# Layer norm, top-query attention and two-expert routed feed-forward network

A Trainium2 kernel in raw Bass, and a series of changes to it. Each change is traced through the code, then its result is given.

The stages `prepare`, `project`, `attend` and `experts` hold raw engine programs whose order across engines comes from counted semaphores. In `project`, 32 batches pass through vector moments, a scalar normalisation, tensor-engine transposes and matmuls into the two-slot `ps_pr` and `ps_k`, and a scalar copy into `k.qvg` and `k.k_t` with squared norms beside it. The sync queue stores the normalised rows, loads and stores expert weights by pairs of batches, and fills `rows_b_dram` and the first 12 tiles of `rows_a_dram`, DRAM lists of 39 tiles each, with unused entries; the scalar queue fills tiles 12 to 39 of `rows_a_dram`. In `attend`, the GpSimd queue scatters each token's rows into both lists after waiting for `b_inited` and `a_inited`. In `experts`, the lists are read tile by tile, pushed through the expert weights and scattered, in the first pass to `partial_dram` and in the second to the output.

## The inputs

The reference program's inputs, by name, type and shape:

~~~text
L0_attn_x: float32 [32, 256, 128]
L0_attn_Wq: float32 [128, 128]
L0_attn_bq: float32 [128]
L0_attn_Wk: float32 [128, 128]
L0_attn_bk: float32 [128]
L0_attn_Wv: float32 [128, 128]
L0_attn_bv: float32 [128]
L0_attn_Wo: float32 [128, 128]
L0_attn_bo: float32 [128]
L0_ffn_centroids: float32 [8, 128]
L0_ffn_Wp: float32 [128, 128]
L0_ffn_bp: float32 [128]
L0_ffn_W1: float32 [8, 128, 512]
L0_ffn_b1: float32 [8, 512]
L0_ffn_W2: float32 [8, 512, 128]
L0_ffn_b2: float32 [8, 128]
~~~

## The kernel

This version passes the check below. Parts that the changes do not touch are left out, as marked.

~~~python
import concourse.bass as bass
from concourse import mybir
from contextlib import ExitStack
import math
F32 = mybir.dt.float32
F32R = mybir.dt.float32r
BF16 = mybir.dt.bfloat16
I32 = mybir.dt.int32
U32 = mybir.dt.uint32
ALU = mybir.AluOpType
ACT = mybir.ActivationFunctionType
AX = mybir.AxisListType
P = 128
B, T, D = 32, 256, 128
H, HD = 16, 8
TOP_Q = min(int(5 * math.log(T)), T)
E, F = 8, 512
LN_EPS, EPS, MAX_NORM, MAX_SQ = 1e-5, 1e-7, 0.95, 0.99
TC = T // P
NT = B * TC
NTOK = B * T
HG = 4
NG = H // HG
SL = HG * TOP_Q
NS = H * TOP_Q
GB = P // H
QB = B // GB
FC = F // P
SPANS = ((0, 9), (9, 19), (19, B))
SN = SPANS[-1][0] * TC
TILE = 256
FULL = NTOK // TILE
LT = FULL + E - 1
LIST = LT * TILE
BW = D + 2
AW = BW + D
NOWHERE = 1 << 20
B_INITS = tuple((5 * n, min(5 * n + 5, LT)) for n in range(8))
A_INITS = tuple((3 * n, 3 * n + 3) for n in range(4))
A_LATE = tuple((12 + 5 * n, min(17 + 5 * n, LT)) for n in range(6))
SCALE = HD ** -0.5
BC = 8
WM = 4 * F + BC
WSLOTS = 3
SLOT_TILES = LT // WSLOTS
assert LT % WSLOTS == 0
BIG = 1e30
TINY = 1e-30
G0 = 2 * D
X0 = G0 + E
NP = X0 + D
KEEP = X0
BO0 = NP
NBR = NP + D
NB1 = E * (FC + 1)
assert B == E * FC
class Chain:
    def __init__(self, eng, sem):
        self.eng, self.sem, self.n = eng, sem, 0
    def __call__(self, ins):
        self.n += 1
        ins.then_inc(self.sem, 1)
        self.eng.wait_ge(self.sem, self.n)
class Nth:
    def __init__(self, it, off, size, count):
        self.it, self.off, self.size, self.count = it, off, size, count
        self.n = it * size + off
        self.known = isinstance(it, int)
    def plus(self, m):
        return Nth(self.it, self.off + m, self.size, self.count)
    @property
    def exists(self):
        return not self.known or 0 <= self.n < self.count
    def mod(self, m):
        assert self.size % m == 0
        return self.off % m
    def after(self, lag):
        return not self.known or self.n >= lag
    def upto(self, lag=0, each=1, part=None, ring=1):
        off = self.off - lag
        within = each if part is None else part + 1
        return self.it * (self.size // ring * each) + (off // ring * each + within)
class Space:
    def __init__(self, nc, stack, stage):
        self.nc, self.stack, self.stage = nc, stack, stage
    def sb(self, name, shape, dt=F32):
        return self.stack.enter_context(self.nc.sbuf_tensor(f"{self.stage}_{name}", shape, dt))
    def ps(self, name, shape, dt=F32):
        return self.stack.enter_context(self.nc.psum_tensor(f"{self.stage}_{name}", shape, dt))
    def sem(self, name):
        return self.stack.enter_context(self.nc.semaphore(f"{self.stage}_{name}"))
def ds(start, size):
    return bass.ds(start, size)
def prepare(nc, k, early, a):
    with ExitStack() as stack:
# ... lines 96 to 133 left out
        def _(sp):
            for dst, src in loads:
                sp.dma_start(dst, src).then_inc(loaded, 16)
            for j in range(2):
                early.load(sp, Nth(0, j, 2, B // 2))
            sp.wait_ge(loaded, 16 * len(loads))
            sp.wait_ge(parts_ready, 1)
            for j in range(3):
                sp.dma_start(k.bias3[j:j + 1, :], parts[:, j, :]).then_inc(parts_moved, 16)
            sp.wait_ge(parts_moved, 48)
        @block.gpsimd
# ... lines 145 to 186 left out
        def _(v):
            chain = Chain(v, chain_v)
            v.wait_ge(loaded, 16 * len(loads))
            chain(v.tensor_tensor(cent_sq[:, :], cent[:, :], cent[:, :], ALU.mult))
            chain(v.tensor_reduce(cn[:, 0:1], cent_sq[:, :], AX.X, ALU.add))
# ... lines 192 to 215 left out
        def _(pe):
            pe.wait_ge(consts, 1)
            pe.wait_ge(loaded, 16 * len(loads))
            pe.wait_ge(cproj_ready, 1)
            pe.transpose(ps_wt[:, :], k.w_proj[:, X0:NP], k.ident[:, :])
# ... lines 221 to 224 left out
            pe.matmul(ps_m[:, 1, :], ones_f[:, :], c_tsq[:, :], start=True, stop=True)
            pe.matmul(ps_m[0:1, 2, :], k.b_cols[:, 1:2], c_t[:, :], start=True, stop=True).then_inc(products, 1)
class Early:
    def __init__(self, nc, s, a):
        self.x_in = s.sb("x_in", [P, 2, 2, TC, D])
        self.x_loaded = [s.sem(f"x_loaded{i}") for i in range(2)]
        self.x_d = a["x"].rearrange("(w b) (c p) d -> p w (b c) d", p=P, b=2)
    def load(self, eng, pair):
        i = pair.mod(2)
        eng.dma_start(self.x_in[:, i, :, :, :].rearrange("p b c d -> p (b c) d"),
                      self.x_d[:, ds(pair.n, 1), :, :].rearrange("p w c d -> p (w c) d")).then_inc(self.x_loaded[i], 16)
class Ahead:
    RX, RB, READY = 4, 6, 2
    def __init__(self, nc, k, s, a):
        self.idx_row = s.sb("idx_row", [P, 2, NS])
        self.x_in = s.sb("x_again", [P, self.RX, TC, D])
        self.row_b = s.sb("row_b", [P, self.RB, TC, BW])
        self.idx_loaded = [s.sem(f"idx_loaded{i}") for i in range(2)]
        self.x_loaded = [s.sem(f"x_loaded{i}") for i in range(self.RX)]
        self.b_loaded = [s.sem(f"b_loaded{i}") for i in range(self.RB)]
        self.x_d = a["x"].rearrange("b (c p) d -> p b c d", p=P)
        self.xn_d = k.xn_dram[:, :].rearrange("(b c p) d -> p b c d", p=P, c=TC)
        self.idx_d = k.idx_dram[:, :].rearrange("(b h) r -> b (h r)", h=H)
    def load_idx(self, eng, b):
        eng.dma_start(self.idx_row[:, b % 2, :], self.idx_d[b:b + 1, :].to_broadcast([P, NS])
                      ).then_inc(self.idx_loaded[b % 2], 16)
    def load_x(self, eng, b):
        eng.dma_start(self.x_in[:, b % self.RX, :, :], self.x_d[:, b:b + 1, :, :].rearrange("p b c d -> p (b c) d")
                      ).then_inc(self.x_loaded[b % self.RX], 16)
    def load_b(self, eng, b):
        eng.dma_start(self.row_b[:, b % self.RB, :, 0:D], self.xn_d[:, b:b + 1, :, :].rearrange("p b c d -> p (b c) d")
                      ).then_inc(self.b_loaded[b % self.RB], 16)
def project(nc, k, early, ahead, a):
    XR = 4
    RANKS, CHOICES, LAG = 11, 14, 5
    GN = max(e - b for b, e in SPANS) * TC
    with ExitStack() as stack:
        s = Space(nc, stack, "project")
        xn = s.sb("xn", [P, XR, TC, D])
        xn_t = s.sb("xn_t", [P, 2, T])
        stats = s.sb("stats", [P, 2, TC, 6])
        mv = s.sb("mv", [P, XR, TC, 2])
        squares = s.sb("squares", [P, B + LAG, 2, TC])
        roots = s.sb("roots", [P, B + LAG, 2, TC])
        shift = s.sb("shift", [P, XR, TC])
        minus_mean = s.sb("minus_mean", [P, XR, TC])
        sq = s.sb("sq", [P, 2, TC, D])
        w_raw = s.sb("w_raw", [P, 2, 2, 2 * P])
        w_split = s.sb("w_split", [P, 2, 2, 2, 2 * P], F32R)
        q_norm = s.sb("q_norm", [P, TC, B, H])
# ... lines 275 to 296 left out
        own_spot = run
        steps_up = s.sb("steps_up", [P, 2, E, NT])
        zeros = s.sb("zeros", [P, E])
        total = s.sb("total", [P, 2, E])
        tiles_i = s.sb("tiles_i", [P, 2, E], I32)
        tiles_f = s.sb("tiles_f", [P, 2, E])
        ends = s.sb("ends", [P, 2, E])
        ps_xt = s.ps("ps_xt", [P, 2, T])
        ps_pr = [s.ps(f"ps_pr{i}", [P, TC, 512]) for i in range(2)]
        ps_k = [s.ps(f"ps_k{i}", [P, T]) for i in range(2)]
        ps_late = s.ps("ps_late", [P, 512])
        ps_qn, ps_idx = ps_late[:, 0:T], ps_late[:, T:T + P]
        ps_rank, ps_cnt = [ps_pr[j][:, 0, :] for j in range(2)], [ps_pr[j][:, 1, :] for j in range(2)]
        xn_stored, w_loaded, w_stored = ([s.sem(f"{n}{i}") for i in range(2)] for n in ("xn_stored", "w_loaded", "w_stored"))
        (bias_stored, w_hi_made, w_made, stats_made, aggregated, var_ready, rstd_ready, xn_made, x_tposed, xt_copied,
         projected, kept) = (s.sem(n) for n in (
            "bias_stored", "w_hi_made", "w_made", "stats_made", "aggregated", "var_ready", "rstd_ready", "xn_made",
            "x_tposed", "xt_copied", "projected", "kept"))
        (shift_made, squared, summed, qn_tposed, qn_copied, topped, idx_stored, idx_loaded, idx_tposed, measured, chosen, ranked,
         place_links, rad_links, rad_made, root_made) = (s.sem(n) for n in (
            "shift_made", "squared", "summed", "qn_tposed", "qn_copied", "topped", "idx_stored", "idx_loaded", "idx_tposed", "measured", "chosen",
            "ranked", "place_links", "rad_links", "rad_made", "root_made"))
        block = stack.enter_context(nc.Block())
        x_in, x_loaded = early.x_in, early.x_loaded
        xn_d = k.xn_dram[:, :].rearrange("(w c p) d -> p w c d", p=P, c=2 * TC)
        w1_d = a["W1"].rearrange("e d (u c f) -> d e u c f", u=2, c=2)
        w2_d = a["W2"].rearrange("e (u c f) d -> f e u c d", u=2, c=2)
# ... lines 324 to 326 left out
        assert B // 2 == E * 2 and FC == 4
        first, last_batch = Nth(0, 0, B, B), Nth(0, B - 1, B, B)
        def pair_of(b):
            return Nth(0, b.off // 2, B // 2, B // 2)
        def batches(step):
            for off in range(B):
                step(Nth(0, off, B, B))
        def phase(b, lag):
            return (b.n - lag) // GB, (b.n - lag) % GB
        def own(g):
            return slice(SPANS[g][0] * TC, SPANS[g][1] * TC)
        def width(g):
            return (SPANS[g][1] - SPANS[g][0]) * TC
        b_unused, a_unused = (tile[:, :, :].rearrange("p h c -> p (h c)") for tile in (k.unused_b, k.unused_a))
        def init_tiles(eng, list_d, tile, t0, t1, inited):
            eng.dma_start(list_d[t0 * TILE:t1 * TILE, :].rearrange("(t p h) c -> p t (h c)", p=P, h=2),
                          tile.unsqueeze(1).to_broadcast([P, t1 - t0, tile.shape[1]])).then_inc(inited, 16)
        def over_experts(ap):
            return ap.unsqueeze(2).to_broadcast([P, ap.shape[1], E])
        def over_tokens(ap, n):
            return ap.unsqueeze(1).to_broadcast([P, n, E])
        @block.sync
        def _(sp):
            def load_w(w):
                i = w.mod(2)
                if w.after(2):
                    sp.wait_ge(w_made, w.upto(lag=2))
                for n, w_d in enumerate((w1_d, w2_d)):
                    sp.dma_start(w_raw[:, i, n, :].rearrange("p (c f) -> p c f", c=2),
                                 w_d[:, w.off // 2, w.mod(2), :, :]).then_inc(w_loaded[i], 16)
            def store_w(w):
                i = w.mod(2)
                sp.wait_ge(w_made, w.upto())
                sp.dma_start(ws_d[:, w.off // 2, :, w.mod(2), :],
                             w_split[:, i, :, :, :].rearrange("p n a m -> p (n a) m").bitcast(F32)).then_inc(w_stored[i], 16)
            def store_idx(g):
                sp.wait_ge(topped, (g + 1) * (RANKS + 1))
                sp.dma_start(idx_of[:, g, :], idx_f[:, g, :]).then_inc(idx_stored, 16)
            def load_idx(g):
                sp.wait_ge(idx_stored, 16 * (g + 1))
                sp.dma_start(idx_rows[g * 32:(g + 1) * 32, :], idx_quads[g * 32:(g + 1) * 32, :]).then_inc(idx_loaded, 16)
            sp.dma_start(k.w_dram[:, 4 * F:WM].rearrange("(e p) m -> p e m", p=P), k.expert_bias[:, :, :]).then_inc(bias_stored, 16)
            load_w(pair_of(first))
            def step(w):
                i = w.mod(2)
                sp.wait_ge(xn_made, w.upto(each=2))
                sp.dma_start(xn_d[:, ds(w.n, 1), :, :].rearrange("p w c d -> p (w c) d"),
                             xn[:, 2 * i:2 * i + 2, :, :].rearrange("p b c d -> p (b c) d")).then_inc(xn_stored[i], 16)
                if w.plus(2).exists:
                    early.load(sp, w.plus(2))
                if w.after(1):
                    store_w(w.plus(-1))
                if w.plus(1).exists:
                    load_w(w.plus(1))
                for n, (t0, t1) in enumerate(B_INITS):
                    if w.n == n:
                        init_tiles(sp, k.rows_b_dram, b_unused, t0, t1, k.b_inited)
                if w.n == 9:
                    init_tiles(sp, k.partial_dram, k.zero_rows, FULL, LT, k.partial_inited)
                for n, (t0, t1) in enumerate(A_INITS):
                    if w.n == 12 + n:
                        init_tiles(sp, k.rows_a_dram, a_unused, t0, t1, k.a_inited)
                g, at = w.n // 4 - 2, w.n % 4
                if g >= 0 and at == 2:
                    store_idx(g)
                if g >= 0 and at == 3:
                    load_idx(g)
            for off in range(B // 2):
                step(Nth(0, off, B // 2, B // 2))
            store_w(pair_of(last_batch))
            store_idx(2)
            load_idx(2)
# ... lines 399 to 414 left out
        def _(g_):
# ... lines 416 to 458 left out
            def step(b):
                root(b.n + 3)
                if b.mod(2) == 0:
                    w = pair_of(b)
                    i = w.mod(2)
                    g_.wait_ge(w_hi_made, w.upto())
                    if w.after(2):
                        g_.wait_ge(w_stored[i], w.upto(lag=2, each=16, ring=2))
                    g_.tensor_tensor(w_split[:, i, :, 1, :], w_raw[:, i, :, :], w_split[:, i, :, 0, :].bitcast(F32), ALU.subtract
                                     ).then_inc(w_made, 1)
                for g, (_, b1) in enumerate(SPANS):
                    if 0 <= b.n - b1 - 2 < 6:
                        measure(g, b.n - b1 - 2)
# ... lines 472 to 474 left out
            for part in range(6):
                measure(len(SPANS) - 1, part)
            g_.wait_ge(rad_made, 1)
            g_.tensor_tensor(k.root[:, :, 0:SN], k.rad[:, :, 0:SN], k.pow_half[:, 0:2 * SN].rearrange("p (s n) -> p s n", s=2),
# ... lines 479 to 485 left out
        def _(v):
            def moments(b, between, after):
                i, x = b.mod(2), b.mod(XR)
                if b.after(XR):
                    v.wait_ge(xn_made, b.upto(lag=XR))
                v.wait_ge(x_loaded[x // 2], pair_of(b).upto(each=16, ring=2))
                for c in range(TC):
                    last = v.bn_stats(stats[:, i, c, :], x_in[:, x // 2, x % 2, c, :])
                last.then_inc(stats_made, 1)
                between()
                v.wait_ge(stats_made, b.upto())
                for c in range(TC):
                    last = v.bn_aggr(mv[:, x, c, :], stats[:, i, c, :])
                last.then_inc(aggregated, 1)
                after()
                v.wait_ge(aggregated, b.upto())
                v.tensor_scalar(minus_mean[:, x, :], mv[:, x, :, 0], -1.0, None, ALU.mult)
                v.tensor_scalar(squares[:, b.n, 0, :], mv[:, x, :, 1], LN_EPS, None, ALU.add).then_inc(var_ready, 1)
            def sums(b):
                v.wait_ge(kept, b.upto())
                v.tensor_scalar(squares[:, b.n + LAG, 1, :], norm_sq[:, b.n * TC:(b.n + 1) * TC], EPS * EPS, None, ALU.max
                                ).then_inc(squared, 1)
                v.tensor_reduce(q_norm[:, :, ds(b.n, 1), :].rearrange("p c b h -> p (c b) h"),
                                k.q_of(b).rearrange("p c (h d) -> p c h d", d=HD), AX.X, ALU.add, apply_absolute_value=True
                                ).then_inc(summed, 1)
            def rank(g, n):
                i, r = g % 2, n // 3 * 8
                if n == 0:
                    v.wait_ge(qn_copied, g + 1)
                if g + n:
# ... lines 516 to 525 left out
            def choose(g, n):
                i, sl, w = g % 2, own(g), width(g)
                m = (n - 3) % 6
                j = (n - 3) // 6
                d, c = dist[:, 0:w, :], code[:, 0:w, :]
                if n == 0:
                    v.wait_ge(measured, 1 + (g + 1) * 12)
                if g + n:
                    v.wait_ge(chosen, g * CHOICES + n)
                if n == 0:
                    last = v.reciprocal(denom[:, i, 0:w, :], denom[:, i, 0:w, :])
                elif n == 1:
                    last = v.tensor_tensor(d, denom[:, i, 0:w, :], diff[:, i, 0:w, :], ALU.mult)
                elif n == 2:
                    last = v.tensor_scalar(d, d, 1.0, 1.0 + EPS, ALU.add, ALU.max)
                elif m == 0:
                    last = v.tensor_reduce(k.arg[:, j, sl], d, AX.X, ALU.min)
                elif m == 1:
                    last = v.tensor_tensor(c, d, over_experts(k.arg[:, j, sl]), ALU.is_equal)
                elif m == 2:
                    last = v.scalar_tensor_tensor(c, c, -float(E), over_tokens(k.expert_id[:, :], w), ALU.mult, ALU.add)
                elif m == 3:
                    last = v.tensor_reduce(best[:, 0:w], c, AX.X, ALU.min)
                elif m == 4:
                    last = v.tensor_tensor(hot[:, j, sl, :], c, over_experts(best[:, 0:w]), ALU.is_equal)
                else:
                    last = v.scalar_tensor_tensor(d, hot[:, 0, sl, :], BIG, d, ALU.mult, ALU.add)
                last.then_inc(chosen, 1)
            def nothing():
                pass
            for j in range(3):
                moments(first.plus(j), nothing, nothing)
            def step(b):
                g, at = phase(b, 11)
                ranks = {1: (0, 1), 2: (2, 3), 3: (4, 5), 4: (6, 7), 5: (8, 9, 10)}.get(at + 1, ()) if g >= 0 else ()
                h, choices = 0, ()
                for span, (_, b1) in enumerate(SPANS):
                    when, each = b.n - b1 - 8, 2 if span == 0 else 3
                    if 0 <= when and when * each < CHOICES:
                        h, choices = span, tuple(range(when * each, min(CHOICES, (when + 1) * each)))
                def rank_one():
                    for n in ranks[0:1]:
                        rank(g, n)
                def rank_more():
                    for n in ranks[1:]:
                        rank(g, n)
                if b.plus(3).exists:
                    moments(b.plus(3), rank_one, rank_more)
                else:
                    rank_one()
                    rank_more()
                for n in choices[0:1]:
                    choose(h, n)
                if b.plus(-2).exists:
                    sums(b.plus(-2))
                for n in choices[1:]:
                    choose(h, n)
            batches(step)
            sums(last_batch.plus(-1))
            sums(last_batch)
            v.memset(zeros[:, :], 0.0)
            v.memset(steps_up[:, :, :, :], 0.0)
            rad_chain = Chain(v, rad_links)
            def radicand(n0, n1):
                own_n = slice(n0, n1)
                v.tensor_scalar(k.rad[:, :, own_n], k.arg[:, :, own_n], -1.0, None, ALU.add)
                rad_chain(v.tensor_scalar(a_plus[:, :, own_n], k.arg[:, :, own_n], 1.0, None, ALU.add))
                v.tensor_tensor(k.rad[:, :, own_n], k.rad[:, :, own_n], a_plus[:, :, own_n], ALU.mult).then_inc(rad_made, 1)
            last_span = len(SPANS) - 1
            v.wait_ge(chosen, last_span * CHOICES)
            radicand(0, SN)
# ... lines 597 to 637 left out
        def _(pe):
            def turn(b):
                i = b.mod(2)
                pe.wait_ge(xn_made, b.upto())
                if b.after(1):
                    pe.wait_ge(xt_copied, b.upto(lag=1))
                for c in range(TC):
                    last = pe.transpose(ps_xt[:, i, c * P:(c + 1) * P], xn[:, b.mod(XR), c, :], k.ident[:, :])
                last.then_inc(x_tposed, 1)
            def turn_sums(g):
                pe.wait_ge(summed, (g + 1) * GB)
                if g:
                    pe.wait_ge(qn_copied, g)
                for c in range(TC):
                    last = pe.transpose(ps_qn[:, c * P:(c + 1) * P],
                                        q_norm[:, c, g * GB:(g + 1) * GB, :].rearrange("p b h -> p (b h)"), k.ident[:, :])
                last.then_inc(qn_tposed, 1)
            turn(first)
            def step(b):
                i = b.mod(2)
                if b.plus(1).exists:
                    turn(b.plus(1))
                g, at = phase(b, 10)
                if g >= 0 and at == 0:
                    turn_sums(g)
                pe.wait_ge(xt_copied, b.upto())
                if b.after(2):
                    pe.wait_ge(kept, b.upto(lag=2))
                for c in range(TC):
                    pe.matmul(ps_pr[i][:, c, 0:NP], k.ones_bf[0:3, :], k.bias3[:, 0:NP], start=True, stop=False)
                    pe.matmul(ps_pr[i][:, c, 0:NP], xn_t[:, i, c * P:(c + 1) * P], k.w_proj[:, :], start=False, stop=True)
                pe.matmul(ps_k[i][:, :], k.wk[:, :], xn_t[:, i, :], start=True, stop=True).then_inc(projected, 1)
            batches(step)
            turn_sums(QB - 1)
            pe.wait_ge(kept, B)
            for spans, columns in ((len(SPANS) - 1, slice(0, SN)), (len(SPANS), slice(SN, NT))):
                pe.wait_ge(chosen, spans * CHOICES)
                for j in range(2):
                    mask = hot[:, j, columns, :].rearrange("p n e -> p e n")
                    pe.matmul(ps_rank[j].rearrange("p (e n) -> p e n", e=E)[:, :, columns], k.minus_rest[:, :], mask,
                              start=True, stop=True)
                    last = pe.matmul(ps_cnt[j].rearrange("p (e n) -> p e n", e=E)[:, :, columns], k.ones_bf[:, :], mask,
                                     start=True, stop=True)
            last.then_inc(ranked, 1)
            pe.wait_ge(idx_loaded, 16 * QB)
            pe.transpose(ps_idx[0:SL, :], idx_rows[:, :], k.ident[:, :]).then_inc(idx_tposed, 1)
        @block.scalar
        def _(act):
            def copy_xt(b):
                i = b.mod(2)
                act.wait_ge(x_tposed, b.upto())
                if b.after(2):
                    act.wait_ge(projected, b.upto(lag=2))
                act.activation(xn_t[:, i, :], ps_xt[:, i, :], ACT.Copy).then_inc(xt_copied, 1)
            def copy_sums(g):
                act.wait_ge(qn_tposed, g + 1)
                if g >= 2:
                    act.wait_ge(topped, (g - 1) * (RANKS + 1))
                act.activation(qn_t[:, g % 2, :], ps_qn, ACT.Copy).then_inc(qn_copied, 1)
            def norm(b):
                x = b.mod(XR)
                if b.after(XR):
                    act.wait_ge(xn_stored[x // 2], pair_of(b).upto(lag=2, each=16, ring=2))
                    act.wait_ge(x_tposed, b.upto(lag=XR))
                act.wait_ge(shift_made, b.upto())
                for c in range(TC):
                    last = act.activation(xn[:, x, c, :], x_in[:, x // 2, x % 2, c, :], ACT.Identity,
                                          bias=shift[:, x, c:c + 1], scale=roots[:, b.n, 0, c:c + 1])
                last.then_inc(xn_made, 1)
            norm(first)
            norm(first.plus(1))
            copy_xt(first)
            def step(b):
                i = b.mod(2)
                if b.plus(1).exists:
                    copy_xt(b.plus(1))
                if b.plus(2).exists:
                    norm(b.plus(2))
                g, at = phase(b, 10)
                if g >= 0 and at == 0:
                    copy_sums(g)
                if i == 0:
                    w = pair_of(b)
                    act.wait_ge(w_loaded[w.mod(2)], w.upto(each=32, ring=2))
                    if w.after(2):
                        act.wait_ge(w_stored[w.mod(2)], w.upto(lag=2, each=16, ring=2))
                    act.activation(w_split[:, w.mod(2), :, 0, :], w_raw[:, w.mod(2), :, :], ACT.Copy).then_inc(w_hi_made, 1)
                act.wait_ge(projected, b.upto())
                act.activation(k.qvg[:, ds(b.n * TC, TC), :], ps_pr[i][:, :, 0:KEEP], ACT.Copy)
                act.activation(k.k_t[:, ds(b.n * T, T)], ps_k[i][:, :], ACT.Identity, bias=k.b_cols[:, 0:1])
                for c in range(TC):
                    last = act.activation(sq[:, i, c, :], ps_pr[i][:, c, X0:NP], ACT.Square,
                                          accum_out=norm_sq[:, ds(b.n * TC + c, 1)])
                last.then_inc(kept, 1)
            batches(step)
            copy_sums(QB - 1)
            for t0, t1 in A_LATE:
                init_tiles(act, k.rows_a_dram, a_unused, t0, t1, k.a_inited)
            act.wait_ge(rad_made, 2)
            act.activation(k.root[:, :, SN:NT], k.rad[:, :, SN:NT], ACT.Sqrt)
class Slots:
    def __init__(self, nc, k, s):
        self.k = k
        self.w = s.sb("w", [P, WSLOTS, WM], F32R)
        self.w_d = k.w_dram[:, :].rearrange("(e p) m -> p e m", p=P)
        self.w1_loaded, self.w2_loaded = ([s.sem(f"{n}{i}") for i in range(WSLOTS)] for n in ("w1_loaded", "w2_loaded"))
    def load_up(self, eng, i, e):
        eng.dma_start(self.w[:, i, 0:2 * F].bitcast(F32), self.w_d[:, ds(e, 1), 0:2 * F].rearrange("p e m -> p (e m)")
                      ).then_inc(self.w1_loaded[i], 16)
    def load_down(self, eng, i, e):
        eng.dma_start(self.w[:, i, 2 * F:WM].bitcast(F32), self.w_d[:, ds(e, 1), 2 * F:WM].rearrange("p e m -> p (e m)")
                      ).then_inc(self.w2_loaded[i], 16)
    def load_first(self, eng, i):
        e = eng.value_load(self.k.tile_expert[:, i, 1:2], min_val=0, max_val=E - 1)
        self.load_up(eng, i, e)
        self.load_down(eng, i, e)
def attend(nc, k, slots, ahead):
    RX, RA, RB, LEAD = ahead.RX, 5, ahead.RB, 5
    with ExitStack() as stack:
# ... lines 757 to 795 left out
        def batches(step):
            for off in range(B):
                step(Nth(0, off, B, B))
        def v_of(b, c, g):
            n = b.n * TC + c
            return k.qvg[:, n:n + 1, D + 32 * g:D + 32 * (g + 1)].rearrange("p o d -> p (o d)")
        def hot_of(b, c, g):
            halves = pick[:, b.mod(2), c, g * SL:(g + 1) * SL].bitcast(BF16)
            return halves.rearrange("p (s w) -> p s w", w=2)[:, :, 1]
        @block.sync
        def _(sp):
            def load_x(b):
                if b.after(RX):
                    sp.wait_ge(based, b.upto(lag=RX))
                ahead.load_x(sp, b.n)
            def load_idx(b):
                if b.after(2):
                    sp.wait_ge(pick_made, b.upto(lag=2))
                ahead.load_idx(sp, b.n)
# ... lines 815 to 825 left out
            def init_partial(e):
                partial_d = k.partial_dram[:, :].rearrange("(t p h) d -> t p (h d)", p=P, h=2)
                t = sp.value_load(k.last_tile[:, 1, e:e + 1], min_val=0, max_val=LT - 1)
                sp.dma_start(partial_d[ds(t, 1), :, :].rearrange("t p c -> (t p) c"), k.zero_rows).then_inc(k.partial_inited, 16)
            for n in range(2):
                load_a(first.plus(n))
                load_idx(first.plus(2 + n))
            def step(b):
                if b.plus(4).exists:
                    load_idx(b.plus(4))
                if b.plus(2).exists:
                    load_x(b.plus(2))
                    load_a(b.plus(2))
                if b.n > 0 and b.plus(LEAD).exists:
                    load_b(b.plus(LEAD))
                if 8 <= b.n < 8 + E:
                    init_partial(b.n - 8)
# ... lines 843 to 847 left out
        def _(g):
            def scatter_a(b):
                i, n = b.n % RA, b.n * TC
                g.wait_ge(a_loaded[i], 16 * (b.n // RA + 1))
                g.wait_ge(a_meta, b.upto())
                for c in range(TC):
                    g.indirect_dma_start(out=k.rows_a_dram[:, :], in_=row_a[:, i, c, :], in_offset=None,
                                         out_offset=bass.IndirectOffsetOnAxis(ap=k.place[:, n + c, 0:1], axis=0)
                                         ).then_inc(a_sent[i], 16)
            def scatter_b(b):
                i, n = b.n % RB, b.n * TC
                g.wait_ge(b_loaded[i], 16 * (b.n // RB + 1))
                g.wait_ge(b_meta, b.upto())
                for c in range(TC):
                    g.indirect_dma_start(out=k.rows_b_dram[:, :], in_=row_b[:, i, c, :], in_offset=None,
                                         out_offset=bass.IndirectOffsetOnAxis(ap=k.place[:, n + c, 1:2], axis=0)
                                         ).then_inc(b_sent[i], 16)
            g.wait_ge(k.b_inited, 16 * len(B_INITS))
            def step(b):
                if b.n == LEAD:
                    g.wait_ge(k.a_inited, 16 * (len(A_INITS) + len(A_LATE)))
                scatter_b(b)
                if b.plus(-LEAD).exists:
                    scatter_a(b.plus(-LEAD))
            batches(step)
            for n in range(B - LEAD, B):
                scatter_a(first.plus(n))
            for i in range(RA):
                g.wait_ge(a_sent[i], 32 * len(range(i, B, RA)))
            for i in range(RB):
                g.wait_ge(b_sent[i], 32 * len(range(i, B, RB)))
            g.wait_ge(k.partial_inited, 16 * (E + 1))
        @block.vector
        def _(v):
# ... lines 882 to 897 left out
            def maxes(b):
# ... lines 899 to 902 left out
                for half in range(2):
                    v.tensor_reduce(minus_max[:, i, 2 * half:2 * half + 2], ps_s[:, 2 * half:2 * half + 2, :], AX.X, ALU.max,
                                    negate=True).then_inc(maxed, 1)
            def mask_o(b):
                i = b.mod(2)
# ... lines 908 to 919 left out
            def normalise(b):
# ... lines 921 to 925 left out
                v.tensor_tensor(sel[:, i, :].rearrange("p (g w) -> p g w", g=NG), ps_o2.rearrange("p (g w) -> p g w", g=NG),
                                rden[:, i, :].unsqueeze(2).to_broadcast([SL, NG, HG * HD]), ALU.mult).then_inc(sel_made, 1)
            def base(b):
                i = b.n % RA
# ... lines 930 to 935 left out
            def meta_a(b):
                v.tensor_copy(row_a[:, b.n % RA, :, D:BW], k.meta[:, b.n * TC:(b.n + 1) * TC, 0, :]).then_inc(a_meta, 1)
# ... lines 938 to 943 left out
            def weigh(own, v0, v1):
                tile_link(v.reciprocal(usum[:, own], usum[:, own]))
                v.tensor_tensor(k.meta[:, own, 0, 1], v1, usum[:, own], ALU.mult)
                v.tensor_tensor(k.meta[:, own, 1, 1], v0, usum[:, own], ALU.mult).then_inc(weights_made, 1)
# ... lines 948 to 989 left out
            def step(b):
                back(b)
                if b.plus(1).exists:
                    maxes(b.plus(1))
                mask_o(b)
                if b.plus(2).exists:
                    mask_q(b.plus(2))
                if b.plus(-1).exists:
                    base(b.plus(-1))
                    meta_a(b.plus(-1))
                v.wait_ge(exped, b.upto(each=2))
                v.reciprocal(rden[:, b.mod(2), :], den[:, b.mod(2), :]).then_inc(inverted, 1)
                normalise(b)
                if b.plus(3).exists:
                    select(b.plus(3), 0)
                    select(b.plus(3), 1)
                if 5 <= b.n < 9:
                    late_weights(b.n - 5)
                if 16 <= b.n < 20:
                    tables(b.n - 16)
                if b.plus(LEAD).n == SN // TC:
                    v.wait_ge(weights_made, 2)
                if b.n > 0 and b.plus(LEAD).exists:
                    meta_b(b.plus(LEAD))
# ... lines 1014 to 1017 left out
        def _(act):
            def back(b):
# ... lines 1020 to 1026 left out
                act.wait_ge(apart_made, b.upto())
                act.activation(place_back[:, i, 2:4, :], apart[:, :, :], ACT.Relu, bias=1.0, scale=-1.0).then_inc(back_too, 1)
            def exps(b, half):
                i = b.mod(2)
# ... lines 1031 to 1039 left out
            def attention(b):
                act.wait_ge(placed, b.upto())
                if b.after(2):
                    act.wait_ge(out_made, b.upto(lag=2))
                act.activation(at[:, b.mod(2), :], ps_at, ACT.Copy).then_inc(at_copied, 1)
            def turned(b, half):
                i = b.mod(2)
                act.wait_ge(p_tposed, b.upto(each=2, part=half))
                if half == 0 and b.after(2):
                    act.wait_ge(valued, b.upto(lag=2))
                act.activation(p_t[:, i, :, half * 2 * SL:(half + 1) * 2 * SL], ps_p[half], ACT.Copy).then_inc(p_copied, 1)
            exps(first, 0)
            exps(first, 1)
            turned(first, 0)
            def step(b):
                back(b)
                turned(b, 1)
                if b.plus(1).exists:
                    exps(b.plus(1), 0)
                if b.plus(-1).exists:
                    attention(b.plus(-1))
                if b.plus(1).exists:
                    exps(b.plus(1), 1)
                    turned(b.plus(1), 0)
# ... lines 1064 to 1093 left out
            def turn(b, half):
                i = b.mod(2)
                pe.wait_ge(exped, b.upto(each=2, part=half))
                if b.after(1):
                    pe.wait_ge(p_copied, b.upto(lag=1, each=2, part=half))
                if half and b.plus(1).exists:
                    pe.wait_ge(q_masked, b.plus(1).upto())
                for n in range(2):
                    for c in range(TC):
                        last = pe.transpose(ps_p[half][:, c, n * SL:(n + 1) * SL], probs[:, i, 2 * half + n, c * P:(c + 1) * P],
                                            k.ident[0:SL, 0:SL])
                last.then_inc(p_tposed, 1)
# ... lines 1106 to 1115 left out
            def turn_o(b):
                pe.wait_ge(o_masked, b.upto())
                pe.transpose(ps_o2, o_t[:, b.mod(2), :], k.ident[:, :]).then_inc(o_turned, 1)
# ... lines 1119 to 1142 left out
            def step(b):
                if b.plus(1).exists:
                    scores(b.plus(1))
                turn(b, 1)
                if b.plus(-1).exists:
                    place(b.plus(-1))
                values(b)
                if b.plus(2).exists:
                    gather(b.plus(2))
                if b.plus(-1).exists:
                    output(b.plus(-1))
                turn_o(b)
                if b.plus(1).exists:
                    turn(b.plus(1), 0)
# ... lines 1157 to 1159 left out
def experts(nc, k, slots, out):
    N = 2 * LT
    RING, PR, YT, YR, WR = 10, 4, 6, 8, WSLOTS
    with ExitStack() as stack:
# ... lines 1164 to 1192 left out
        def tile_of(j):
            return j % WR * SLOT_TILES + j % LT // WR
        def second(j):
            return j >= LT
        def rows_of(j):
            width = BW if second(j) else AW
            return rows[:, j % RING, 0:2 * width].rearrange("p (h c) -> p h c", h=2)
        def late(t):
            return 2 if not second(t) else 4 if t < LT + 11 else 3 if t < LT + 21 else 2
        def finished(j):
            return [t for t in range(N) if t + late(t) == j]
        def sent(j):
            return [(r, 32 * len(range(r, j, YR))) for r in range(YR) if r < j]
# ... lines 1206 to 1247 left out
        def _(g):
            list_bound, token_bound = g.snap(LIST - 1), g.snap(NTOK - 1)
            for j in range(N):
                r = j % YR
                g.wait_ge(y_copied, j + 1)
                for h_ in range(2):
                    if second(j):
                        g.indirect_dma_start(out=out_d, out_offset=bass.IndirectOffsetOnAxis(ap=dest[:, r, h_:h_ + 1], axis=0),
                                             in_=y_rows[:, r, h_, :], in_offset=None,
                                             bounds_check=token_bound, oob_is_err=False).then_inc(scattered[r], 16)
                    else:
                        g.indirect_dma_start(out=k.partial_dram[:, :],
                                             out_offset=bass.IndirectOffsetOnAxis(ap=dest[:, r, h_:h_ + 1], axis=0),
                                             in_=y_rows[:, r, h_, :], in_offset=None,
                                             bounds_check=list_bound, oob_is_err=False).then_inc(scattered[r], 16)
            for r, count in sent(N):
                g.wait_ge(scattered[r], count)
        @block.tensor
        def _(pe):
            def turn_in(j):
# ... lines 1268 to 1270 left out
                for h_ in range(2):
                    last = pe.transpose(ps_x[:, h_ * P:(h_ + 1) * P], rows_of(j)[:, h_, 0:D], k.ident[:, :])
                last.then_inc(x_tposed, 1)
            def three(out, w_hi, w_lo, m_hi, m_lo, start, stop):
                pe.matmul(out, w_hi, m_hi, start=start, stop=False)
# ... lines 1276 to 1320 left out
        def _(act):
            for j in range(N):
                i, n = j % 2, j % WR
                act.wait_ge(w2_loaded[n], 16 * (j // WR + 1))
                for half in range(2):
# ... lines 1326 to 1333 left out
                    if j >= 2:
                        act.wait_ge(downed, j - 1)
                    act.activation(h_hi[:, i, part, :], h[:, i, part, :], ACT.Copy).then_inc(h_hi_made, 1)
        @block.vector
        def _(v):
            def x_split(j):
                i = j % 2
                v.wait_ge(x_tposed, j + 1)
                if j >= 2:
                    v.wait_ge(upped, 2 * (j - 1))
# ... lines 1344 to 1355 left out
            def y_add(j):
# ... lines 1357 to 1359 left out
                if j >= YT:
                    v.wait_ge(y_tposed, j - YT + 1)
                v.tensor_scalar(y_t[:, j % YT, :], ps_y[:, :], bias[:, n, FC:FC + 1], None, ALU.add).then_inc(y_made, 1)
            def y_copy(j):
                r, own = j % YR, rows_of(j)
# ... lines 1365 to 1368 left out
                if second(j):
                    v.wait_ge(partial_loaded[j % PR], 16 * len(range(j, LT - 1, -PR)))
                for h_ in range(2):
                    before = partial[:, j % PR, h_, :] if second(j) else own[:, h_, BW:AW]
# ... lines 1373 to 1386 left out
class Kept:
    def __init__(self, nc, s):
# ... lines 1389 to 1424 left out
        self.xn_dram = nc.dram_tensor("xn_scratch", (NTOK, D), F32).ap()
        self.partial_dram = nc.dram_tensor("partial_scratch", (LIST, D), F32).ap()
        self.rows_a_dram = nc.dram_tensor("rows_a_scratch", (LIST, AW), F32).ap()
        self.rows_b_dram = nc.dram_tensor("rows_b_scratch", (LIST, BW), F32).ap()
        self.w_dram = nc.dram_tensor("w_scratch", (E * P, WM), F32).ap()
        self.idx_dram = nc.dram_tensor("idx_scratch", (B * H, TOP_Q), F32).ap()
    def q_of(self, b):
        return self.qvg[:, ds(b.n * TC, TC), 0:D]
# ... lines 1433 to 1444 left out
_INS = ["L0_attn_x", "L0_attn_Wq", "L0_attn_bq", "L0_attn_Wk", "L0_attn_bk", "L0_attn_Wv", "L0_attn_bv", "L0_attn_Wo",
        "L0_attn_bo", "L0_ffn_centroids", "L0_ffn_Wp", "L0_ffn_bp", "L0_ffn_W1", "L0_ffn_b1", "L0_ffn_W2", "L0_ffn_b2"]
def kernel(**inputs):
# ... lines 1448 to 1452 left out
    for name in _INS:
        x = _np.ascontiguousarray(inputs[name])
        arrays[f"in_{name}"] = x
        args[name.split("_")[-1]] = nc.dram_tensor(f"in_{name}", x.shape, mybir.dt.from_np(x.dtype), kind="ExternalInput").ap()
    out = nc.dram_tensor("out_0", (B, T, D), F32, kind="ExternalOutput").ap()
# ... lines 1458 to 1461 left out
~~~

## The check

Each version is built for the chip and then run in the instruction-level simulator with its race detector on. The run must end, and the outputs must be finite and agree with the reference within bounds. A version can fail by a data race (a PSUM bank conflict among them), a semaphore race, a deadlock, NaN or inf, wrong values, a read of memory that it has not written, or a refusal by the build. The simulator fills memory that was never written with NaN and refuses most reads of bytes that still belong to an earlier tile.

## Change 1, to the kernel above

~~~diff
--- before.py
+++ after.py
@@ -262,6 +262,7 @@
         s = Space(nc, stack, "project")
         xn = s.sb("xn", [P, XR, TC, D])
         xn_t = s.sb("xn_t", [P, 2, T])
+        bias_all = s.sb("bias_all", [P, KEEP])
         stats = s.sb("stats", [P, 2, TC, 6])
         mv = s.sb("mv", [P, XR, TC, 2])
         squares = s.sb("squares", [P, B + LAG, 2, TC])
@@ -309,9 +310,9 @@
         ps_rank, ps_cnt = [ps_pr[j][:, 0, :] for j in range(2)], [ps_pr[j][:, 1, :] for j in range(2)]
         xn_stored, w_loaded, w_stored = ([s.sem(f"{n}{i}") for i in range(2)] for n in ("xn_stored", "w_loaded", "w_stored"))
         (bias_stored, w_hi_made, w_made, stats_made, aggregated, var_ready, rstd_ready, xn_made, x_tposed, xt_copied,
-         projected, kept) = (s.sem(n) for n in (
+         projected, kept, evicted, bias_spread, bias_kept) = (s.sem(n) for n in (
             "bias_stored", "w_hi_made", "w_made", "stats_made", "aggregated", "var_ready", "rstd_ready", "xn_made",
-            "x_tposed", "xt_copied", "projected", "kept"))
+            "x_tposed", "xt_copied", "projected", "kept", "evicted", "bias_spread", "bias_kept"))
         (shift_made, squared, summed, qn_tposed, qn_copied, topped, idx_stored, idx_loaded, idx_tposed, measured, chosen, ranked,
          place_links, rad_links, rad_made, root_made) = (s.sem(n) for n in (
             "shift_made", "squared", "summed", "qn_tposed", "qn_copied", "topped", "idx_stored", "idx_loaded", "idx_tposed", "measured", "chosen",
@@ -501,8 +502,14 @@
                 v.wait_ge(aggregated, b.upto())
                 v.tensor_scalar(minus_mean[:, x, :], mv[:, x, :, 0], -1.0, None, ALU.mult)
                 v.tensor_scalar(squares[:, b.n, 0, :], mv[:, x, :, 1], LN_EPS, None, ALU.add).then_inc(var_ready, 1)
+            def evict(b):
+                i = b.mod(2)
+                v.wait_ge(projected, b.upto())
+                v.tensor_tensor(k.qvg[:, b.n * TC:(b.n + 1) * TC, :], ps_pr[i][:, :, 0:KEEP],
+                                bias_all[:, :].unsqueeze(1).to_broadcast([P, TC, KEEP]), ALU.add).then_inc(evicted, 1)
             def sums(b):
                 v.wait_ge(kept, b.upto())
+                v.wait_ge(evicted, b.upto())
                 v.tensor_scalar(squares[:, b.n + LAG, 1, :], norm_sq[:, b.n * TC:(b.n + 1) * TC], EPS * EPS, None, ALU.max
                                 ).then_inc(squared, 1)
                 v.tensor_reduce(q_norm[:, :, ds(b.n, 1), :].rearrange("p c b h -> p (c b) h"),
@@ -555,6 +562,9 @@
                 pass
             for j in range(3):
                 moments(first.plus(j), nothing, nothing)
+            v.wait_ge(bias_spread, 1)
+            v.tensor_copy(bias_all[:, :], ps_late[:, 0:KEEP]).then_inc(bias_kept, 1)
+            v.wait_ge(bias_kept, 1)
             def step(b):
                 g, at = phase(b, 11)
                 ranks = {1: (0, 1), 2: (2, 3), 3: (4, 5), 4: (6, 7), 5: (8, 9, 10)}.get(at + 1, ()) if g >= 0 else ()
@@ -574,6 +584,8 @@
                 else:
                     rank_one()
                     rank_more()
+                if b.plus(-1).exists:
+                    evict(b.plus(-1))
                 for n in choices[0:1]:
                     choose(h, n)
                 if b.plus(-2).exists:
@@ -581,6 +593,7 @@
                 for n in choices[1:]:
                     choose(h, n)
             batches(step)
+            evict(last_batch)
             sums(last_batch.plus(-1))
             sums(last_batch)
             v.memset(zeros[:, :], 0.0)
@@ -652,6 +665,7 @@
                     last = pe.transpose(ps_qn[:, c * P:(c + 1) * P],
                                         q_norm[:, c, g * GB:(g + 1) * GB, :].rearrange("p b h -> p (b h)"), k.ident[:, :])
                 last.then_inc(qn_tposed, 1)
+            pe.matmul(ps_late[:, 0:KEEP], k.ones_bf[0:3, :], k.bias3[:, 0:KEEP], start=True, stop=True).then_inc(bias_spread, 1)
             turn(first)
             def step(b):
                 i = b.mod(2)
@@ -663,13 +677,15 @@
                 pe.wait_ge(xt_copied, b.upto())
                 if b.after(2):
                     pe.wait_ge(kept, b.upto(lag=2))
+                    pe.wait_ge(evicted, b.upto(lag=2))
                 for c in range(TC):
-                    pe.matmul(ps_pr[i][:, c, 0:NP], k.ones_bf[0:3, :], k.bias3[:, 0:NP], start=True, stop=False)
-                    pe.matmul(ps_pr[i][:, c, 0:NP], xn_t[:, i, c * P:(c + 1) * P], k.w_proj[:, :], start=False, stop=True)
+                    pe.matmul(ps_pr[i][:, c, 0:NP], xn_t[:, i, c * P:(c + 1) * P], k.w_proj[:, :], start=True, stop=False)
+                    pe.matmul(ps_pr[i][:, c, X0:NP], k.ones_bf[0:3, :], k.bias3[:, X0:NP], start=False, stop=True)
                 pe.matmul(ps_k[i][:, :], k.wk[:, :], xn_t[:, i, :], start=True, stop=True).then_inc(projected, 1)
             batches(step)
             turn_sums(QB - 1)
             pe.wait_ge(kept, B)
+            pe.wait_ge(evicted, B)
             for spans, columns in ((len(SPANS) - 1, slice(0, SN)), (len(SPANS), slice(SN, NT))):
                 pe.wait_ge(chosen, spans * CHOICES)
                 for j in range(2):
@@ -723,7 +739,6 @@
                         act.wait_ge(w_stored[w.mod(2)], w.upto(lag=2, each=16, ring=2))
                     act.activation(w_split[:, w.mod(2), :, 0, :], w_raw[:, w.mod(2), :, :], ACT.Copy).then_inc(w_hi_made, 1)
                 act.wait_ge(projected, b.upto())
-                act.activation(k.qvg[:, ds(b.n * TC, TC), :], ps_pr[i][:, :, 0:KEEP], ACT.Copy)
                 act.activation(k.k_t[:, ds(b.n * T, T)], ps_k[i][:, :], ACT.Identity, bias=k.b_cols[:, 0:1])
                 for c in range(TC):
                     last = act.activation(sq[:, i, c, :], ps_pr[i][:, c, X0:NP], ACT.Square,
~~~

The copy of `ps_pr` into `k.qvg` moves from the scalar to the vector engine, which adds a stored `bias_all`, and the bias matmul shrinks to columns `X0:NP`. Two things are to be checked: whether `evict` and the `ACT.Square` reads never touch one bank of `ps_pr` at the same time, and whether the group over columns `0:KEEP` is complete when read.

`evict` reads `ps_pr[i][:, :, 0:KEEP]` on the vector engine, and `ACT.Square` reads `ps_pr[i][:, c, X0:NP]`. Each `c` row is 512 fp32, one 2 KiB bank, so columns 0 to 264 and 264 to 392 share a bank on all 128 partitions. For batch b both readers wait for `projected` at b + 1. In vector step b + 1, `evict(b)` stands ahead of the `sums` of batch b - 1, so the highest `kept` seen by then is b - 1, batch b - 2. On the scalar side, the `evicted` wait behind `projected`, `pe.wait_ge(evicted, b.upto(lag=2))`, reaches batch b - 2. Neither read is behind the other. The PSUM page of the Trainium skill says two engines reading one bank and quadrant together raise a collision and mostly get wrong data. Batch 0 already holds this race, in `ps_pr[0]`.

Columns `0:KEEP` are complete. One `start=True` matmul writes them, the second touches `X0:NP` only, and a later matmul counts `projected`, matmuls finishing in program order. `bias_all` supplies their bias. The bank is what breaks.

Verdict: it fails with a data race.

Result: the version failed with a data race.

~~~text
PsumBankConflict: PSUM bank conflict (core 0): Activation READ(project_ps_pr0) and the earlier DVE READ(project_ps_pr0) both use PSUM bank 1, partitions 0-31, and nothing orders them: the earlier instruction is DVE instruction #53 and engine Activation is only synchronized with DVE instructions through #39. Two engines may not access one 2048-byte PSUM bank within the same 32-partition quadrant at the same time, reads included and whether or not their bytes overlap (here partitions 0-127 on DVE and 0-127 on Activation): the bank is one single-ported RAM per partition and the hardware does not arbitrate. On trn2 the NEFF runs to completion and NRT reports TRAINIUM_NC_ERROR_TYPE_PSUM_COLLISION (NRT_EXEC_COMPLETED_WITH_ERR, code 1004), a colliding read can return corrupted data and a colliding Activation or DVE write is mostly dropped; measured for every pairing of a PE write, an Activation read or write and a DVE read or write in one block, clean across quadrants and across banks. Order the two with a semaphore wait, or put them on different banks. (neuron-cc's scheduler fences such pairs, in a pass concourse does not run; Tile serializes the accesses to each PSUM bank.)
[cut]
~~~

## Change 2, to the kernel above

~~~diff
--- before.py
+++ after.py
@@ -35,9 +35,8 @@
 BW = D + 2
 AW = BW + D
 NOWHERE = 1 << 20
-B_INITS = tuple((5 * n, min(5 * n + 5, LT)) for n in range(8))
-A_INITS = tuple((3 * n, 3 * n + 3) for n in range(4))
-A_LATE = tuple((12 + 5 * n, min(17 + 5 * n, LT)) for n in range(6))
+B_INITS = {0: (0, 6), 1: (6, 12), 2: (12, 17), 13: (17, 22), 14: (22, 27), 15: (27, 32)}
+A_INITS = tuple((5 * n, min(5 * n + 5, LT)) for n in range(8))
 SCALE = HD ** -0.5
 BC = 8
 WM = 4 * F + BC
@@ -262,6 +261,7 @@
         s = Space(nc, stack, "project")
         xn = s.sb("xn", [P, XR, TC, D])
         xn_t = s.sb("xn_t", [P, 2, T])
+        bias_all = s.sb("bias_all", [P, KEEP])
         stats = s.sb("stats", [P, 2, TC, 6])
         mv = s.sb("mv", [P, XR, TC, 2])
         squares = s.sb("squares", [P, B + LAG, 2, TC])
@@ -309,9 +309,9 @@
         ps_rank, ps_cnt = [ps_pr[j][:, 0, :] for j in range(2)], [ps_pr[j][:, 1, :] for j in range(2)]
         xn_stored, w_loaded, w_stored = ([s.sem(f"{n}{i}") for i in range(2)] for n in ("xn_stored", "w_loaded", "w_stored"))
         (bias_stored, w_hi_made, w_made, stats_made, aggregated, var_ready, rstd_ready, xn_made, x_tposed, xt_copied,
-         projected, kept) = (s.sem(n) for n in (
+         projected, kept, evicted, bias_spread, bias_kept) = (s.sem(n) for n in (
             "bias_stored", "w_hi_made", "w_made", "stats_made", "aggregated", "var_ready", "rstd_ready", "xn_made",
-            "x_tposed", "xt_copied", "projected", "kept"))
+            "x_tposed", "xt_copied", "projected", "kept", "evicted", "bias_spread", "bias_kept"))
         (shift_made, squared, summed, qn_tposed, qn_copied, topped, idx_stored, idx_loaded, idx_tposed, measured, chosen, ranked,
          place_links, rad_links, rad_made, root_made) = (s.sem(n) for n in (
             "shift_made", "squared", "summed", "qn_tposed", "qn_copied", "topped", "idx_stored", "idx_loaded", "idx_tposed", "measured", "chosen",
@@ -378,14 +378,10 @@
                     store_w(w.plus(-1))
                 if w.plus(1).exists:
                     load_w(w.plus(1))
-                for n, (t0, t1) in enumerate(B_INITS):
-                    if w.n == n:
-                        init_tiles(sp, k.rows_b_dram, b_unused, t0, t1, k.b_inited)
-                if w.n == 9:
+                if w.n in B_INITS:
+                    init_tiles(sp, k.rows_b_dram, b_unused, *B_INITS[w.n], k.b_inited)
+                if w.n == 12:
                     init_tiles(sp, k.partial_dram, k.zero_rows, FULL, LT, k.partial_inited)
-                for n, (t0, t1) in enumerate(A_INITS):
-                    if w.n == 12 + n:
-                        init_tiles(sp, k.rows_a_dram, a_unused, t0, t1, k.a_inited)
                 g, at = w.n // 4 - 2, w.n % 4
                 if g >= 0 and at == 2:
                     store_idx(g)
@@ -731,7 +727,8 @@
                 last.then_inc(kept, 1)
             batches(step)
             copy_sums(QB - 1)
-            for t0, t1 in A_LATE:
+            init_tiles(act, k.rows_b_dram, b_unused, FULL, LT, k.b_inited)
+            for t0, t1 in A_INITS:
                 init_tiles(act, k.rows_a_dram, a_unused, t0, t1, k.a_inited)
             act.wait_ge(rad_made, 2)
             act.activation(k.root[:, :, SN:NT], k.rad[:, :, SN:NT], ACT.Sqrt)
@@ -862,10 +859,10 @@
                     g.indirect_dma_start(out=k.rows_b_dram[:, :], in_=row_b[:, i, c, :], in_offset=None,
                                          out_offset=bass.IndirectOffsetOnAxis(ap=k.place[:, n + c, 1:2], axis=0)
                                          ).then_inc(b_sent[i], 16)
-            g.wait_ge(k.b_inited, 16 * len(B_INITS))
+            g.wait_ge(k.b_inited, 16 * (len(B_INITS) + 1))
             def step(b):
                 if b.n == LEAD:
-                    g.wait_ge(k.a_inited, 16 * (len(A_INITS) + len(A_LATE)))
+                    g.wait_ge(k.a_inited, 16 * len(A_INITS))
                 scatter_b(b)
                 if b.plus(-LEAD).exists:
                     scatter_a(b.plus(-LEAD))
~~~

The initialising writes of `rows_b_dram` and `rows_a_dram` are divided anew between the sync and scalar queues, the `partial_dram` one moves to pair 12, and an unused `bias_all` and three semaphores are added. Two things are to be checked: whether `B_INITS` and the scalar write cover all LT tiles and match the `b_inited` wait, and whether `A_INITS` does so for `a_inited`.

`B_INITS` is keyed by pair: tiles 0 to 6, 6 to 12 and 12 to 17 in pairs 0, 1 and 2, then 17 to 22, 22 to 27 and 27 to 32 in pairs 13, 14 and 15. The sync loop runs `range(B // 2)`, 16 pairs, so all six keys are met. The scalar queue adds `FULL` to `LT`, tiles 32 to 39. Seven DMAs cover 39 tiles once each, so the two queues need no order between them. They count 7 × 16 = 112, and `16 * (len(B_INITS) + 1)` is 112. The wait asks for the whole total, so every write has landed before the first `scatter_b`.

`A_INITS` now holds eight spans, seven of five tiles and the last 35 to 39. The sync loop over it is gone, and the scalar queue issues all eight: 128 counts, equal to `16 * len(A_INITS)`. That wait stands in step `LEAD`, ahead of the first `scatter_a`. `partial_inited` still gets 1 + 8 increments of 16, the 144 of `16 * (E + 1)`. Step 12 issues its `partial_dram` write ahead of pair 15's `load_w`, whose count the last `store_w` awaits through `w_made`; an increment lands after its engine's earlier writes, so that write has landed before `init_partial` can touch the same tiles. The diff gives `bias_all` and the three semaphores to no instruction.

Verdict: it passes the check.

Result: the version passed the check.

## Change 3, to the kernel above

~~~diff
--- before.py
+++ after.py
@@ -262,6 +262,7 @@
         s = Space(nc, stack, "project")
         xn = s.sb("xn", [P, XR, TC, D])
         xn_t = s.sb("xn_t", [P, 2, T])
+        bias_all = s.sb("bias_all", [P, KEEP])
         stats = s.sb("stats", [P, 2, TC, 6])
         mv = s.sb("mv", [P, XR, TC, 2])
         squares = s.sb("squares", [P, B + LAG, 2, TC])
@@ -303,15 +304,17 @@
         ends = s.sb("ends", [P, 2, E])
         ps_xt = s.ps("ps_xt", [P, 2, T])
         ps_pr = [s.ps(f"ps_pr{i}", [P, TC, 512]) for i in range(2)]
-        ps_k = [s.ps(f"ps_k{i}", [P, T]) for i in range(2)]
+        ps_ky = [s.ps(f"ps_ky{i}", [P, 2, T]) for i in range(2)]
+        ps_k = [ps_ky[i][:, 0, :] for i in range(2)]
+        ps_y = [ps_ky[i][:, 1, :].rearrange("p (c d) -> p c d", c=TC) for i in range(2)]
         ps_late = s.ps("ps_late", [P, 512])
         ps_qn, ps_idx = ps_late[:, 0:T], ps_late[:, T:T + P]
         ps_rank, ps_cnt = [ps_pr[j][:, 0, :] for j in range(2)], [ps_pr[j][:, 1, :] for j in range(2)]
         xn_stored, w_loaded, w_stored = ([s.sem(f"{n}{i}") for i in range(2)] for n in ("xn_stored", "w_loaded", "w_stored"))
         (bias_stored, w_hi_made, w_made, stats_made, aggregated, var_ready, rstd_ready, xn_made, x_tposed, xt_copied,
-         projected, kept) = (s.sem(n) for n in (
+         projected, kept, evicted, bias_spread, bias_kept) = (s.sem(n) for n in (
             "bias_stored", "w_hi_made", "w_made", "stats_made", "aggregated", "var_ready", "rstd_ready", "xn_made",
-            "x_tposed", "xt_copied", "projected", "kept"))
+            "x_tposed", "xt_copied", "projected", "kept", "evicted", "bias_spread", "bias_kept"))
         (shift_made, squared, summed, qn_tposed, qn_copied, topped, idx_stored, idx_loaded, idx_tposed, measured, chosen, ranked,
          place_links, rad_links, rad_made, root_made) = (s.sem(n) for n in (
             "shift_made", "squared", "summed", "qn_tposed", "qn_copied", "topped", "idx_stored", "idx_loaded", "idx_tposed", "measured", "chosen",
@@ -501,8 +504,14 @@
                 v.wait_ge(aggregated, b.upto())
                 v.tensor_scalar(minus_mean[:, x, :], mv[:, x, :, 0], -1.0, None, ALU.mult)
                 v.tensor_scalar(squares[:, b.n, 0, :], mv[:, x, :, 1], LN_EPS, None, ALU.add).then_inc(var_ready, 1)
+            def evict(b):
+                i = b.mod(2)
+                v.wait_ge(projected, b.upto())
+                v.tensor_tensor(k.qvg[:, b.n * TC:(b.n + 1) * TC, :], ps_pr[i][:, :, 0:KEEP],
+                                bias_all[:, :].unsqueeze(1).to_broadcast([P, TC, KEEP]), ALU.add).then_inc(evicted, 1)
             def sums(b):
                 v.wait_ge(kept, b.upto())
+                v.wait_ge(evicted, b.upto())
                 v.tensor_scalar(squares[:, b.n + LAG, 1, :], norm_sq[:, b.n * TC:(b.n + 1) * TC], EPS * EPS, None, ALU.max
                                 ).then_inc(squared, 1)
                 v.tensor_reduce(q_norm[:, :, ds(b.n, 1), :].rearrange("p c b h -> p (c b) h"),
@@ -555,6 +564,9 @@
                 pass
             for j in range(3):
                 moments(first.plus(j), nothing, nothing)
+            v.wait_ge(bias_spread, 1)
+            v.tensor_copy(bias_all[:, :], ps_late[:, 0:KEEP]).then_inc(bias_kept, 1)
+            v.wait_ge(bias_kept, 1)
             def step(b):
                 g, at = phase(b, 11)
                 ranks = {1: (0, 1), 2: (2, 3), 3: (4, 5), 4: (6, 7), 5: (8, 9, 10)}.get(at + 1, ()) if g >= 0 else ()
@@ -574,6 +586,8 @@
                 else:
                     rank_one()
                     rank_more()
+                if b.plus(-1).exists:
+                    evict(b.plus(-1))
                 for n in choices[0:1]:
                     choose(h, n)
                 if b.plus(-2).exists:
@@ -581,6 +595,7 @@
                 for n in choices[1:]:
                     choose(h, n)
             batches(step)
+            evict(last_batch)
             sums(last_batch.plus(-1))
             sums(last_batch)
             v.memset(zeros[:, :], 0.0)
@@ -652,6 +667,7 @@
                     last = pe.transpose(ps_qn[:, c * P:(c + 1) * P],
                                         q_norm[:, c, g * GB:(g + 1) * GB, :].rearrange("p b h -> p (b h)"), k.ident[:, :])
                 last.then_inc(qn_tposed, 1)
+            pe.matmul(ps_late[:, 0:KEEP], k.ones_bf[0:3, :], k.bias3[:, 0:KEEP], start=True, stop=True).then_inc(bias_spread, 1)
             turn(first)
             def step(b):
                 i = b.mod(2)
@@ -663,13 +679,17 @@
                 pe.wait_ge(xt_copied, b.upto())
                 if b.after(2):
                     pe.wait_ge(kept, b.upto(lag=2))
+                    pe.wait_ge(evicted, b.upto(lag=2))
+                pe.matmul(ps_y[i], k.ones_bf[0:3, :], k.bias3[:, X0:NP].unsqueeze(1).to_broadcast([3, TC, D]),
+                          start=True, stop=False)
                 for c in range(TC):
-                    pe.matmul(ps_pr[i][:, c, 0:NP], k.ones_bf[0:3, :], k.bias3[:, 0:NP], start=True, stop=False)
-                    pe.matmul(ps_pr[i][:, c, 0:NP], xn_t[:, i, c * P:(c + 1) * P], k.w_proj[:, :], start=False, stop=True)
-                pe.matmul(ps_k[i][:, :], k.wk[:, :], xn_t[:, i, :], start=True, stop=True).then_inc(projected, 1)
+                    pe.matmul(ps_pr[i][:, c, 0:KEEP], xn_t[:, i, c * P:(c + 1) * P], k.w_proj[:, 0:KEEP], start=True, stop=True)
+                    pe.matmul(ps_y[i][:, c, :], xn_t[:, i, c * P:(c + 1) * P], k.w_proj[:, X0:NP], start=False, stop=(c == TC - 1))
+                pe.matmul(ps_k[i], k.wk[:, :], xn_t[:, i, :], start=True, stop=True).then_inc(projected, 1)
             batches(step)
             turn_sums(QB - 1)
             pe.wait_ge(kept, B)
+            pe.wait_ge(evicted, B)
             for spans, columns in ((len(SPANS) - 1, slice(0, SN)), (len(SPANS), slice(SN, NT))):
                 pe.wait_ge(chosen, spans * CHOICES)
                 for j in range(2):
@@ -723,7 +743,6 @@
                         act.wait_ge(w_stored[w.mod(2)], w.upto(lag=2, each=16, ring=2))
                     act.activation(w_split[:, w.mod(2), :, 0, :], w_raw[:, w.mod(2), :, :], ACT.Copy).then_inc(w_hi_made, 1)
                 act.wait_ge(projected, b.upto())
-                act.activation(k.qvg[:, ds(b.n * TC, TC), :], ps_pr[i][:, :, 0:KEEP], ACT.Copy)
                 act.activation(k.k_t[:, ds(b.n * T, T)], ps_k[i][:, :], ACT.Identity, bias=k.b_cols[:, 0:1])
                 for c in range(TC):
                     last = act.activation(sq[:, i, c, :], ps_pr[i][:, c, X0:NP], ACT.Square,
~~~

The projection is split between `ps_pr` and a new `ps_y` sharing a bank with `ps_k`, and the vector engine fills `k.qvg` with `bias_all` added. Two things are to be checked: whether the columns that `ACT.Square` reads are those the matmuls of that batch write, and whether the `start=True` flags in `ps_ky` leave the accumulation in `ps_y` intact.

`KEEP` equals `X0`, 264, and `NP` is 392. The tensor step now writes `ps_pr[i][:, c, 0:KEEP]`, columns 0 to 264, and sends the product with `k.w_proj[:, X0:NP]` to `ps_y[i]`. The scalar step still gives `ps_pr[i][:, c, X0:NP]` to `ACT.Square`, columns 264 to 392, which these matmuls no longer touch. In batch 0 the scalar engine passes `projected` at 1, and its first `ACT.Square` reads columns of `ps_pr[0]` that were never written. That read also shares a bank with `evict`, with no wait between the two, but the columns are unwritten whichever engine goes first, so the run stops at that read.

`ps_ky[i]` is 2 × 256 fp32, one 2 KiB bank. The bias matmul opens `ps_y[i]` with `start=True`, two matmuls add 128 columns each, and then `ps_k[i]` starts with `start=True`. The PSUM page of the Trainium skill says such a start clears the bank's written bits and leaves the data. Matmuls finish in order, so the finished sum in `ps_y[i]` stays intact, but no square reads it.

Verdict: it reads memory that it has not written, or goes out of bounds.

Result: the version read memory that it had not written, or went out of bounds.

~~~text
RuntimeError: Attempt to read data for psum tensor project_ps_pr0 (id: 6) accessed memory that's uninitialized
~~~
